# A change to a kernel

A Trainium2 kernel in raw Bass. Each change is traced through the code before it is run; then its result is given, and at the end why.

## The inputs

The reference program's inputs, by name, type and shape:

~~~text
x: float32 [16, 256, 256]
ctx_1024: float32 [16, 256, 256]
L0_attn_W_attn: float32 [256, 768]
L0_attn_b_attn: float32 [768]
L0_attn_W_proj: float32 [256, 256]
L0_attn_b_proj: float32 [256]
L0_xattn_Wq: float32 [256, 1024]
L0_xattn_bq: float32 [1024]
L0_xattn_Wk: float32 [256, 1024]
L0_xattn_bk: float32 [1024]
L0_xattn_Wv: float32 [256, 1024]
L0_xattn_bv: float32 [1024]
L0_xattn_Wo: float32 [1024, 256]
L0_xattn_bo: float32 [256]
L0_ffn_weight_q: int8 [256, 256]
L0_ffn_weight_scale: float32 [256]
L0_ffn_bias: float32 [256]
~~~

## The kernel

This version passes the check below.

~~~python
from contextlib import ExitStack
import numpy as np
import concourse.bass as bass
from concourse import mybir
NB, T, C = 16, 256, 256
P = 128
QT = T // P
KC = C // P
H = 16
D1 = C // H
D2 = 64
N2 = H * D2
SC = P + T
STEPS = 2 * H
SLOTS = 6
EPS = 1e-5
QEPS = 1e-6
ROUND = 12582912.0
BIG = 3.0e38
ROPE_BASE = 10000.0
Q_PARTS = (0, 0, 0, 1, 1, 2)
K_PARTS = (0, 1, 2, 0, 1, 0)
PRODUCTS = ((0, 0), (0, 1), (1, 0))
UNITS = [
    (0, "q0", -1), (1, "k0", -1), (2, "q1", -1), (3, "k1", -1), (7, "o2", -2), (8, "v0", -1),
    (9, "v1", -1), (10, "q2", -1), (11, "xT", 1), (12, "k2", -1), (13, "qq", 1), (14, "q3", -1),
    (15, "xqT", -2), (16, "kk", 1), (17, "ffn", -2), (18, "v2", -1), (19, "vv", 1), (20, "v3", -1),
    (21, "k3", -1), (22, "ctxT", 0), (23, "o1", 0), (29, "x1T", 0),
]
EARLY = ("k0", "v0", "k1", "v1", "k2", "v2", "k3", "v3")
EARLY_STEP = 24
MIDDLE_STEPS = (15, 19)
O2_STEPS = (4, 5, 6, 7)
LOOP_FROM, LOOP_TO = 3, NB - 1
OUT_USES = 2 + H // 2
def there(b):
    return not isinstance(b, int) or 0 <= b < NB
def head_of(i, t):
    if t < 0:
        i, t = i - 1, t + STEPS
    b = i if t < H else i - 1
    if not there(b):
        return None
    if isinstance(i, int) and i == 0:
        count = t
    elif isinstance(i, int) and i == NB:
        count = STEPS * NB - 2 * H + t
    else:
        count = STEPS * i + (t - H)
    return (1, b, t, count) if t < H else (2, b, t - H, count)
def out_use(i, t):
    if t < 0:
        i, t = i - 1, t + STEPS
    if t < H:
        use = t // 8 if isinstance(i, int) and i == 0 else OUT_USES * i + (t // 8 - 8)
        return use, t % 8 == 0, t % 8 == 7
    p = (t - H) // 2
    use = OUT_USES * NB - 8 + p if isinstance(i, int) and i == NB else OUT_USES * i + (p - 6)
    return use, t % 2 == 0, t % 2 == 1
def copy_slot(t):
    t %= STEPS
    return t % 6 if t < 24 else t % 4
def group_of(t):
    size = 4 if t % STEPS < H else 2
    return t - t % size, t - t % size + size
def slot_free(i, t):
    last = max(u for u in range(t - STEPS, t) if copy_slot(u) == copy_slot(t))
    head = head_of(i, group_of(last)[1] - 1)
    return head[3] + 1 if head else 0
def out_parity(t):
    t %= STEPS
    return (t // 8 if t < H else (t - H) // 2) % 2
def units_of(i):
    units = [(step, what, n % 2) for n, (step, what, off) in enumerate(UNITS)
             if there(i + off) and not (isinstance(i, int) and i + off == 0 and what in EARLY)]
    if isinstance(i, int) and i == 0:
        units += [(EARLY_STEP + n, what, (n + 1) % 2) for n, what in enumerate(EARLY)]
        units.sort(key=lambda u: u[0])
    return units
def uses_before(i, what):
    units = units_of(i)
    place = [u[1] for u in units].index(what)
    bank = units[place][2]
    before = [u for j in range(-1, i) for u in units_of(j)] + units[:place]
    return bank, sum(u[2] == bank for u in before)
def bank_use(i, what, back=0):
    if isinstance(i, int):
        body = i - back
        return uses_before(0 if body == 1 and what in EARLY else body, what)
    per_body = len(UNITS) // 2
    bank, first = uses_before(LOOP_FROM - back, what)
    assert uses_before(LOOP_FROM + 1 - back, what) == (bank, first + per_body)
    return bank, per_body * i + (first - per_body * LOOP_FROM)
def units_at(i, t):
    return [what for step, what, _ in units_of(i) if step == t]
def wait(engine, sem, value):
    if isinstance(value, int) and value <= 0:
        return
    engine.wait_ge(sem, value)
def build(nc, x, ctx_in, w_attn, bqk, bqk_swapped, bv1, w_proj, b_proj, wq, bq, wk, bk, wv, bv, wo, bo,
          wf, wf_scale, bf, ident_in, rel_in, mask_in, rope_in, rope_col_in, out):
    f32, f32r, bf16, i8 = mybir.dt.float32, mybir.dt.float32r, mybir.dt.bfloat16, mybir.dt.int8
    ACT = mybir.ActivationFunctionType
    ALU = mybir.AluOpType
    AX = mybir.AxisListType
    start = 2 ** (-2 ** (-(np.log2(H) - 3)))
    slopes = [float(np.float32(start * start ** h)) for h in range(H)]
    with ExitStack() as stack:
        def sb(name, shape, dt=f32):
            return stack.enter_context(nc.sbuf_tensor(name, shape, dt))
        def bank(name):
            return stack.enter_context(nc.psum_tensor(name, [P, 512], f32))
        def sem(name):
            return stack.enter_context(nc.semaphore(name))
        w1_hl = [sb(f"w1_{n}", [P, KC, 3 * C], f32r) for n in "hl"]
        wq_hl = [sb(f"wq_{n}", [P, KC, N2], f32r) for n in "hl"]
        wk_hl = [sb(f"wk_{n}", [P, KC, N2], f32r) for n in "hl"]
        wv_hl = [sb(f"wv_{n}", [P, KC, N2], f32r) for n in "hl"]
        rope_col = sb("rope_col", [P, 2, 4])
        bqk_c = sb("bqk_c", [P, 2, 4])
        bqk_t = sb("bqk_t", [P, 2, 4])
        bqk_r = sb("bqk_r", [P, 4])
        bv1_c = sb("bv1_c", [P, KC])
        wp = sb("wp", [P, KC, C])
        bp_b = sb("bp_b", [P, C])
        bq_c = sb("bq_c", [P, N2 // P])
        bk_c = sb("bk_c", [P, N2 // P])
        bv_c = sb("bv_c", [P, N2 // P])
        wo_s = sb("wo_s", [P, N2 // P, C])
        bo_b = sb("bo_b", [P, C])
        wf_w = sb("wf_w", [P, KC, C // 4], mybir.dt.int32)
        wfT = sb("wfT", [P, KC, C], bf16)
        ws_b = sb("ws_b", [P, C])
        bf_b = sb("bf_b", [P, C])
        ident = sb("ident", [P, P])
        ident_b = sb("ident_b", [P, P], bf16)
        mask1 = sb("mask1", [P, T])
        alibi = sb("alibi", [P, H, T])
        minus_half = sb("minus_half", [P, QT])
        x_in = sb("x_in", [P, QT, C])
        c_in = sb("c_in", [P, QT, C])
        xT_hl = [sb(f"xT_{n}", [P, KC, T], f32r) for n in "hl"]
        qk1 = sb("qk1", [P, 4, T])
        parts = sb("parts", [P, 2, 3, KC, T], bf16)
        q_st = sb("q_st", [SLOTS * D1, H, T], bf16)
        k_st = sb("k_st", [SLOTS * D1, H, T], bf16)
        v1 = sb("v1", [P, QT, H // 2, 64])
        resid1 = sb("resid1", [P, QT, C])
        y1T = sb("y1T", [P, KC, T])
        x1 = sb("x1", [P, QT, C])
        x1T_hl = [sb(f"x1T_{n}", [P, KC, T], f32r) for n in "hl"]
        cT_hl = [sb(f"cT_{n}", [P, KC, T], f32r) for n in "hl"]
        q2 = sb("q2", [P, H // 2, T])
        k2 = sb("k2", [P, H // 2, T])
        v2 = sb("v2", [P, QT, N2])
        y2T = sb("y2T", [P, H // 2, T])
        w1 = alibi[:, 0:6].rearrange("p (k n) t -> p k (n t)", k=KC)
        w1r = alibi[:, 6:10].rearrange("p (k n) t -> p k (n t)", k=KC)
        rope = alibi[:, 10:14].rearrange("p (k n) t -> p k (n t)", k=KC)
        rope_t = y2T[:, 0:4].rearrange("p (k n) t -> p k (n t)", k=KC)
        rel, mask2 = y2T[:, 4], y2T[:, 5]
        wq_raw, wk_raw = (a[:].rearrange("p (k n) t -> p k (n t)", k=KC) for a in (q2, k2))
        wv_raw = v2
        resid2 = sb("resid2", [P, QT, C])
        x2 = sb("x2", [P, QT, C])
        resid3 = x2
        xq = sb("xq", [P, QT, C], bf16)
        xqT = sb("xqT", [P, KC, T], bf16)
        y_out = sb("y_out", [P, QT, C])
        x_div = y_out
        amax = sb("amax", [P, QT])
        x_inv = sb("x_inv", [P, QT])
        x_scale = sb("x_scale", [P, QT])
        ln_t = sb("ln_t", [P, QT, C])
        ln_s = [sb(f"ln_s{n}", [P, QT, 6]) for n in range(3)]
        ln_mv = [sb(f"ln_mv{n}", [P, QT, 2]) for n in range(3)]
        ln_v = [sb(f"ln_v{n}", [P, QT]) for n in range(3)]
        ln_r = [sb(f"ln_r{n}", [P, QT]) for n in range(3)]
        masked = sb("masked", [P, 2, SC])
        neg_max = sb("neg_max", [P, 2, 2])
        probs = sb("probs", [P, 2, SC])
        probsT = sb("probsT", [P, 6, SC])
        sums = sb("sums", [P, 2, H, QT])
        recip_h = sb("recip_h", [P, 2, QT, 8])
        recip = sb("recip", [P, 2, QT, P])
        recipT = recip[:].rearrange("p o q d -> p o (q d)")
        wf_b = probs[:, 0, 0:KC * C // 2].bitcast(bf16).rearrange("p (k c) -> p k c", k=KC)
        parts_dram = nc.dram_tensor("parts_dram", (2, 3, KC, P, T), bf16, kind="Internal").ap()
        score_bank = [bank(f"score_bank{n}") for n in range(2)]
        probsT_bank = [bank(f"probsT_bank{n}") for n in range(2)]
        out_bank = [bank(f"out_bank{n}") for n in range(2)]
        proj_bank = [bank(f"proj_bank{n}") for n in range(2)]
        ident_loaded = sem("ident_loaded")
        loaded_first = sem("loaded_first")
        loaded_rest = sem("loaded_rest")
        tables_loaded = sem("tables_loaded")
        setup_pool = sem("setup_pool")
        setup_dve = sem("setup_dve")
        rotated = sem("rotated")
        wf_turned = sem("wf_turned")
        bias_products = sem("bias_products")
        setup_act = sem("setup_act")
        waited = sem("waited")
        x_loaded = sem("x_loaded")
        c_loaded = sem("c_loaded")
        parts_ready = sem("parts_ready")
        parts_stored = sem("parts_stored")
        stacks_loaded = sem("stacks_loaded")
        resid1_ready = sem("resid1_ready")
        resid2_ready = sem("resid2_ready")
        resid3_ready = sem("resid3_ready")
        scale_steps = sem("scale_steps")
        high_ready = sem("high_ready")
        xT_high = sem("xT_high")
        xq_steps = sem("xq_steps")
        acc_ready = sem("acc_ready")
        ln_steps = [sem(f"ln_steps{n}") for n in range(3)]
        ln_dev = [sem(f"ln_dev{n}") for n in range(3)]
        out_stored = sem("out_stored")
        scores_ready = sem("scores_ready")
        max_ready = sem("max_ready")
        probs_ready = sem("probs_ready")
        turned = sem("turned")
        turned_copied = sem("turned_copied")
        pv_done = sem("pv_done")
        recip_h_ready = sem("recip_h_ready")
        recip_ready = sem("recip_ready")
        out_full = sem("out_full")
        recipT_ready = sem("recipT_ready")
        out_taken = sem("out_taken")
        proj_full = [sem(f"proj_full{n}") for n in range(2)]
        proj_taken = [sem(f"proj_taken{n}") for n in range(2)]
        FIRST_LOADS, TABLE_LOADS, REST_LOADS = 5, 3, 14
        FIRST_SETUP = 7
        SETUP = FIRST_SETUP + 2 + H + 3 + 2
        STACK_LOADS = 2 * SLOTS
        PARTS = 6
        LN_VECTOR = 5
        block = stack.enter_context(nc.Block())
        def bodies(engine, body, after_first=lambda: None):
            body(-1)
            after_first()
            for i in range(LOOP_FROM):
                body(i)
            with engine.Fori(LOOP_FROM, LOOP_TO) as i:
                body(i)
            for i in range(LOOP_TO, NB + 2):
                body(i)
        def wait_alone(engine, sem, value):
            engine.wait_ge(sem, value)
            if not isinstance(value, int):
                engine.sem_inc(waited, 1)
        def wait_taken(engine, i, what, back=0):
            n, before = bank_use(i, what, back)
            wait_alone(engine, proj_taken[n], before + 1)
        def tiles(ap):
            return ap.rearrange("(t p) c -> p t c", p=P)
        @block.sync
        def _(sp):
            sp.dma_start(ident[:], ident_in).then_inc(ident_loaded, 16)
            sp.dma_start(x_in[:], tiles(x[0])).then_inc(x_loaded, 16)
            for loaded, loads in (
                (loaded_first, ((w1, tiles(w_attn)), (rope, rope_in.partition_broadcast(P)))),
                (tables_loaded, ((rel, rel_in), (mask2, mask_in[1]), (mask1[:], mask_in[0]))),
                (loaded_rest, (
                    (bq_c[:], bq), (bk_c[:], bk), (bv1_c[:], bv1), (bv_c[:], bv),
                    (bp_b[:], b_proj.partition_broadcast(P)), (bo_b[:], bo.partition_broadcast(P)),
                    (wf_w[:], tiles(wf)), (wk_raw, tiles(wk)), (wv_raw[:], tiles(wv)), (wq_raw, tiles(wq)),
                    (wp[:], tiles(w_proj)), (wo_s[:], tiles(wo)), (ws_b[:], wf_scale.partition_broadcast(P)),
                    (bf_b[:], bf.partition_broadcast(P)),
                )),
            ):
                for dst, src in loads:
                    sp.dma_start(dst, src).then_inc(loaded, 16)
            def body(i):
                if there(i + 1) and there(i):
                    wait_taken(sp, i, "xT", back=1)
                    sp.wait_ge(resid1_ready, i + 1)
                    sp.dma_start(x_in[:], tiles(x[i + 1])).then_inc(x_loaded, 16)
                if there(i):
                    if there(i - 1):
                        wait_taken(sp, i, "ctxT", back=1)
                    sp.dma_start(c_in[:], tiles(ctx_in[i])).then_inc(c_loaded, 16)
                if there(i + 1):
                    b = i + 1
                    for n, (st, order) in enumerate(((q_st, Q_PARTS), (k_st, K_PARTS))):
                        wait_alone(sp, parts_ready, PARTS * b + 3 * n + 3)
                        if there(i):
                            wait_alone(sp, stacks_loaded, 16 * SLOTS * (2 * b - 1 + n))
                        sp.dma_start(parts_dram[n].rearrange("l c p t -> p (l c) t"),
                                     parts[:, n].rearrange("p l c t -> p (l c) t")).then_inc(parts_stored, 16)
                        wait_alone(sp, parts_stored, 32 * b + 16 * n + 16)
                        if there(i):
                            sp.wait_ge(scores_ready, head_of(i, H - 1)[3] + 1)
                        for s in range(SLOTS):
                            sp.dma_start(
                                st[s * D1:(s + 1) * D1],
                                parts_dram[n, order[s]].rearrange("c (h d) t -> d (c h) t", d=D1),
                            ).then_inc(stacks_loaded, 16)
                if there(i - 2):
                    sp.wait_ge(ln_steps[2], LN_VECTOR * (i - 2) + LN_VECTOR)
                    sp.dma_start(tiles(out[i - 2]), y_out[:]).then_inc(out_stored, 16)
            bodies(sp, body)
            sp.wait_ge(out_stored, 16 * NB + 16)
            sp.wait_ge(parts_stored, 32 * NB)
        @block.gpsimd
        def _(pool):
            pool.sem_inc(out_stored, 16)
            nc.gpsimd.memset(minus_half[:], -0.5)
            nc.gpsimd.memset(v1[:], 0.0).then_inc(setup_pool, 1)
            pool.wait_ge(setup_pool, 1)
            def deviation(n, b):
                wait_alone(pool, ln_steps[n], LN_VECTOR * b + 3)
                nc.gpsimd.tensor_scalar(ln_v[n][:], ln_mv[n][:, :, 1], EPS, None, ALU.add).then_inc(ln_dev[n], 1)
                pool.wait_ge(ln_dev[n], 2 * b + 1)
                nc.gpsimd.tensor_tensor(ln_r[n][:], ln_v[n][:], minus_half[:], ALU.pow).then_inc(ln_dev[n], 1)
            def body(i):
                if there(i - 2):
                    b = i - 2
                    deviation(1, b)
                    pool.wait_ge(xq_steps, 4 * b + 2)
                    nc.gpsimd.tensor_tensor(resid3[:], x2[:], bf_b[:].unsqueeze(1).to_broadcast([P, QT, C]),
                                            ALU.add).then_inc(resid3_ready, 1)
                if there(i - 1):
                    b = i - 1
                    pool.wait_ge(ln_steps[0], LN_VECTOR * b + 5)
                    wait(pool, ln_steps[1], LN_VECTOR * (b - 1) + 1 if there(b - 1) else 0)
                    nc.gpsimd.tensor_tensor(resid2[:], x1[:], bo_b[:].unsqueeze(1).to_broadcast([P, QT, C]),
                                            ALU.add).then_inc(resid2_ready, 1)
                if there(i + 1):
                    b = i + 1
                    for n, what in enumerate(("qq", "kk")):
                        cs = slice(KC * n, KC * n + KC)
                        wait_taken(pool, i, what)
                        nc.gpsimd.tensor_tensor(qk1[:, cs], qk1[:, cs], parts[:, n, 0], ALU.subtract
                                                ).then_inc(parts_ready, 1)
                        pool.wait_ge(parts_ready, PARTS * b + 3 * n + 2)
                        nc.gpsimd.tensor_tensor(parts[:, n, 2], qk1[:, cs], parts[:, n, 1], ALU.subtract
                                                ).then_inc(parts_ready, 1)
                if there(i - 2):
                    deviation(2, i - 2)
                if there(i):
                    deviation(0, i)
                if there(i + 1):
                    b = i + 1
                    if there(i):
                        pool.wait_ge(ln_steps[0], LN_VECTOR * i + 1)
                    else:
                        pool.wait_ge(setup_dve, SETUP)
                    pool.wait_ge(x_loaded, 16 * b + 16)
                    nc.gpsimd.tensor_tensor(resid1[:], x_in[:], bp_b[:].unsqueeze(1).to_broadcast([P, QT, C]),
                                            ALU.add).then_inc(resid1_ready, 1)
            bodies(pool, body, lambda: pool.wait_ge(loaded_rest, 16 * REST_LOADS))
        @block.scalar
        def _(act):
            for dst, src in ((rope_col[:], rope_col_in), (bqk_c[:, 0], bqk), (bqk_c[:, 1], bqk_swapped)):
                act.dma_start(dst, src).then_inc(loaded_first, 16)
            act.wait_ge(loaded_first, 16 * FIRST_LOADS)
            for n in range(2):
                act.wait_ge(setup_dve, 3 + n)
                nc.scalar.copy(w1_hl[0][:, :, n * C:(n + 1) * C], w1r[:, :, n * C:(n + 1) * C]).then_inc(setup_act, 1)
            nc.scalar.copy(w1_hl[0][:, :, 2 * C:], w1[:, :, 2 * C:]).then_inc(setup_act, 1)
            def rest_of_setup():
                act.wait_ge(loaded_rest, 16 * REST_LOADS)
                for (high, _), raw in ((wk_hl, wk_raw), (wv_hl, wv_raw[:]), (wq_hl, wq_raw)):
                    nc.scalar.copy(high[:], raw).then_inc(setup_act, 1)
                act.wait_ge(wf_turned, 1)
                nc.scalar.copy(wfT[:], score_bank[0][:].bitcast(bf16)[:, 0:KC * C].rearrange("p (k o) -> p k o", k=KC)
                               ).then_inc(setup_act, 1)
            def unit(i, what):
                bank_n, before = bank_use(i, what)
                full, taken = proj_full[bank_n], proj_taken[bank_n]
                pb = proj_bank[bank_n]
                if what == "xT":
                    act.wait_ge(full, before + 1)
                    nc.scalar.copy(xT_hl[0][:], pb[:].rearrange("p (k t) -> p k t", k=KC)).then_inc(xT_high, 1)
                elif what == "vv":
                    act.wait_ge(full, before + 1)
                    for q in range(QT):
                        dst = v1[:, q].rearrange("p j (a d) -> p j a d", d=D1)[:, :, 0:4:3, :]
                        done = nc.scalar.copy(
                            dst, pb[:, q * C:(q + 1) * C].rearrange("p (j e d) -> p j e d", e=2, d=D1))
                    done.then_inc(taken, 1)
                elif what[0] == "v":
                    n = int(what[1])
                    lo = 512 * (n // 2)
                    act.wait_ge(full, before + 1)
                    nc.scalar.copy(v2[:, n % 2, lo:lo + 512], pb[:]).then_inc(taken, 1)
                elif what in ("qq", "kk"):
                    n, c0 = (0, 0) if what == "qq" else (1, KC)
                    act.wait_ge(full, before + 1)
                    if there(i):
                        wait_alone(act, parts_stored, 32 * (i + 1))
                    for dst in (qk1[:, c0:c0 + KC], parts[:, n, 0]):
                        for c in range(KC):
                            done = nc.scalar.activation(dst[:, c], pb[:, c * T:(c + 1) * T], ACT.Identity,
                                                        bias=bqk_r[:, c0 + c:c0 + c + 1])
                    done.then_inc(taken, 1)
                elif what in ("ctxT", "x1T"):
                    act.wait_ge(full, before + 1)
                    dst = cT_hl[0] if what == "ctxT" else x1T_hl[0]
                    nc.scalar.copy(dst[:], pb[:].rearrange("p (k t) -> p k t", k=KC)).then_inc(high_ready, 1)
                elif what == "xqT":
                    act.wait_ge(full, before + 1)
                    nc.scalar.copy(xqT[:], pb[:].bitcast(bf16)[:, 0:KC * T].rearrange("p (k t) -> p k t", k=KC)
                                   ).then_inc(taken, 1)
                elif what[0] in "qk":
                    dst, bias = (q2, bq_c) if what[0] == "q" else (k2, bk_c)
                    act.wait_ge(full, before + 1)
                    for n in range(2):
                        p = 2 * int(what[1]) + n
                        done = nc.scalar.activation(dst[:, p], pb[:, n * T:(n + 1) * T], ACT.Identity,
                                                    bias=bias[:, p:p + 1])
                    done.then_inc(taken, 1)
            def body(i):
                for t in range(STEPS):
                    if head := head_of(i, t):
                        kind, _, h, n = head
                        act.wait_ge(max_ready, n + 1)
                        wait(act, turned, n - 1)
                        for q, (lo, hi) in enumerate(((0, P), (P, SC))):
                            done = nc.scalar.activation(probs[:, t % 2, lo:hi], masked[:, t % 2, lo:hi], ACT.Exp,
                                                        bias=neg_max[:, t % 2, q:q + 1], scale=-1.0,
                                                        accum_out=sums[:, kind - 1, h, q:q + 1])
                        done.then_inc(probs_ready, 1)
                    if head := head_of(i, t - 2):
                        use, _, last = out_use(i, t - 2)
                        if last:
                            heads, o = 8 if head[0] == 1 else 2, out_parity(t - 2)
                            act.wait_ge(recip_h_ready, use + 1)
                            wait(act, out_taken, use - 1)
                            nc.scalar.copy(
                                recip[:, o].rearrange("p q (h d) -> p q h d", h=heads),
                                recip_h[:, o, :, 0:heads].unsqueeze(3).to_broadcast([P, QT, heads, P // heads]),
                            ).then_inc(recip_ready, 1)
                    if head_of(i, t - 4):
                        use, _, last = out_use(i, t - 4)
                        if last:
                            act.wait_ge(out_full, use + 1)
                            o = out_parity(t - 4)
                            nc.scalar.copy(recipT[:, o], out_bank[o][:, T:2 * T]).then_inc(recipT_ready, 1)
                    for what in units_at(i, t):
                        unit(i, what)
                    if t in MIDDLE_STEPS and there(i + 1):
                        n = MIDDLE_STEPS.index(t)
                        cs = slice(KC * n, KC * n + KC)
                        wait_alone(act, parts_ready, PARTS * (i + 1) + 3 * n + 1)
                        nc.scalar.copy(parts[:, n, 1], qk1[:, cs]).then_inc(parts_ready, 1)
            bodies(act, body, rest_of_setup)
        @block.vector
        def _(dve):
            dve.wait_ge(setup_pool, 1)
            dve.wait_ge(loaded_first, 16 * FIRST_LOADS)
            nc.vector.tensor_tensor(bqk_t[:], bqk_c[:], rope_col[:], ALU.mult).then_inc(setup_dve, 1)
            dve.wait_ge(setup_dve, 1)
            nc.vector.tensor_tensor(bqk_r[:], bqk_t[:, 0], bqk_t[:, 1], ALU.add).then_inc(setup_dve, 1)
            for n in range(2):
                cs = slice(n * C, (n + 1) * C)
                for k in range(KC):
                    pair = w1[:, k, cs].rearrange("p (c two) -> p c two", two=2)
                    sin = rope[:, 1, cs].rearrange("p (c two) -> p c two", two=2)
                    dst = rope_t[:, k, cs].rearrange("p (c two) -> p c two", two=2)
                    for e in range(2):
                        nc.vector.tensor_tensor(dst[:, :, e], pair[:, :, 1 - e], sin[:, :, e], ALU.mult)
                    done = nc.vector.tensor_tensor(w1r[:, k, cs], w1[:, k, cs], rope[:, 0, cs], ALU.mult)
                done.then_inc(rotated, 1)
                dve.wait_ge(rotated, n + 1)
                nc.vector.tensor_tensor(w1r[:, :, cs], w1r[:, :, cs], rope_t[:, :, cs], ALU.add).then_inc(setup_dve, 1)
            for n, src in enumerate((w1r[:, :, 0:C], w1r[:, :, C:], w1[:, :, 2 * C:])):
                dve.wait_ge(setup_act, 1 + n)
                if n < 2:
                    dve.wait_ge(setup_dve, 3 + n)
                nc.vector.tensor_tensor(w1_hl[1][:, :, n * C:(n + 1) * C], src,
                                        w1_hl[0][:, :, n * C:(n + 1) * C].bitcast(f32),
                                        ALU.subtract).then_inc(setup_dve, 1)
            def rest_of_setup():
                dve.wait_ge(tables_loaded, 16 * TABLE_LOADS)
                dve.wait_ge(setup_dve, FIRST_SETUP)
                for h in range(H):
                    nc.vector.scalar_tensor_tensor(alibi[:, h], rel, 8.0 * slopes[h], mask2,
                                                   ALU.mult, ALU.add).then_inc(setup_dve, 1)
                dve.wait_ge(loaded_rest, 16 * REST_LOADS)
                nc.vector.tensor_copy(ident_b[:], ident[:]).then_inc(setup_dve, 1)
                nc.vector.tensor_copy(wf_b, wf_w[:].bitcast(i8)).then_inc(setup_dve, 1)
                for n, ((high, low), raw) in enumerate(((wk_hl, wk_raw), (wv_hl, wv_raw[:]), (wq_hl, wq_raw))):
                    dve.wait_ge(setup_act, 4 + n)
                    nc.vector.tensor_tensor(low[:], raw, high[:].bitcast(f32), ALU.subtract).then_inc(setup_dve, 1)
                dve.wait_ge(bias_products, 1)
                for n, dst in enumerate((bp_b, bo_b)):
                    nc.vector.tensor_tensor(dst[:], dst[:], out_bank[n][:, 0:C], ALU.add).then_inc(setup_dve, 1)
                dve.wait_ge(setup_dve, SETUP)
            def norm_statistics(n, b):
                for q in range(QT):
                    done = nc.vector.bn_stats(ln_s[n][:, q], ln_t[:, q])
                done.then_inc(ln_steps[n], 1)
            def norm_moments(n, b):
                wait_alone(dve, ln_steps[n], LN_VECTOR * b + 1)
                for q in range(QT):
                    nc.vector.bn_aggr(ln_mv[n][:, q], ln_s[n][:, q]).then_inc(ln_steps[n], 1)
            def norm_apply(n, b, dst):
                dve.wait_ge(ln_dev[n], 2 * b + 2)
                for q in range(QT):
                    nc.vector.tensor_scalar(dst[:, q], ln_t[:, q], ln_mv[n][:, q, 0:1], ln_r[n][:, q:q + 1],
                                            ALU.subtract, ALU.mult).then_inc(ln_steps[n], 1)
            def unit(i, what):
                bank_n, before = bank_use(i, what)
                full, taken = proj_full[bank_n], proj_taken[bank_n]
                pb = proj_bank[bank_n]
                halves = pb[:].rearrange("p (q c) -> p q c", q=QT)
                if what == "xT":
                    dve.wait_ge(xT_high, i + 2)
                    nc.vector.tensor_tensor(xT_hl[1][:], halves, xT_hl[0][:].bitcast(f32), ALU.subtract
                                            ).then_inc(taken, 1)
                elif what in ("ctxT", "x1T"):
                    high, low = cT_hl if what == "ctxT" else x1T_hl
                    dve.wait_ge(high_ready, 2 * i + (1 if what == "ctxT" else 2))
                    nc.vector.tensor_tensor(low[:], halves, high[:].bitcast(f32), ALU.subtract).then_inc(taken, 1)
                elif what in ("o1", "o2"):
                    n, b, resid, resid_ready = ((0, i, resid1, resid1_ready) if what == "o1" else
                                                (1, i - 2, resid2, resid2_ready))
                    last, of = (2, i - 2) if what == "o1" else (0, i - 1) if there(i - 1) else (2, i - 3)
                    if there(of):
                        wait_alone(dve, ln_steps[last], LN_VECTOR * of + LN_VECTOR)
                    dve.wait_ge(full, before + 1)
                    dve.wait_ge(resid_ready, b + 1)
                    nc.vector.tensor_tensor(ln_t[:], halves, resid[:], ALU.add).then_inc(taken, 1)
                elif what == "ffn":
                    b = i - 2
                    wait_alone(dve, ln_steps[1], LN_VECTOR * b + LN_VECTOR)
                    dve.wait_ge(full, before + 1)
                    for q in range(QT):
                        done = nc.vector.scalar_tensor_tensor(ln_t[:, q], halves[:, q], x_scale[:, q:q + 1], ws_b[:],
                                                              ALU.mult, ALU.mult)
                    done.then_inc(taken, 1)
            def row_scales(b):
                s = scale_steps
                dve.wait_ge(ln_steps[1], LN_VECTOR * b + 5)
                nc.vector.tensor_reduce(amax[:], x2[:], AX.X, ALU.max, apply_absolute_value=True).then_inc(s, 1)
                dve.wait_ge(s, 3 * b + 1)
                nc.vector.tensor_scalar(x_scale[:], amax[:], QEPS, 1.0 / 127.0, ALU.max, ALU.mult).then_inc(s, 1)
                dve.wait_ge(s, 3 * b + 2)
                nc.vector.reciprocal(x_inv[:], x_scale[:]).then_inc(s, 1)
            def divide(b):
                dve.wait_ge(scale_steps, 3 * b + 3)
                dve.wait_ge(out_stored, 16 * b + 16)
                for q in range(QT):
                    nc.vector.tensor_scalar(x_div[:, q], x2[:, q], x_inv[:, q:q + 1], ROUND, ALU.mult, ALU.add
                                            ).then_inc(xq_steps, 1)
            def quantise(b):
                dve.wait_ge(xq_steps, 4 * b + 2)
                nc.vector.tensor_scalar(x_div[:], x_div[:], ROUND, -128.0, ALU.subtract, ALU.max).then_inc(xq_steps, 1)
                dve.wait_ge(xq_steps, 4 * b + 3)
                nc.vector.tensor_scalar(xq[:], x_div[:], 127.0, None, ALU.min).then_inc(xq_steps, 1)
            def body(i):
                for t in range(STEPS):
                    if head := head_of(i, t):
                        kind, _, h, n = head
                        wait(dve, probs_ready, n - 1)
                        wait_alone(dve, scores_ready, n + 1)
                        for q, (lo, hi) in enumerate(((0, P), (P, SC))):
                            done = nc.vector.tensor_tensor_reduce(
                                out=masked[:, t % 2, lo:hi], in0=score_bank[t % 2][:, lo:hi],
                                in1=(mask1 if kind == 1 else alibi[:, h])[:, T - (hi - lo):T],
                                scale=-0.25 if kind == 1 else -0.125, scalar=BIG, op0=ALU.add, op1=ALU.min,
                                accum_out=neg_max[:, t % 2, q:q + 1])
                        done.then_inc(max_ready, 1)
                    if head := head_of(i, t - 2):
                        kind, _, h, n = head
                        dve.wait_ge(turned, n + 1)
                        wait(dve, pv_done, slot_free(i, t - 2))
                        nc.vector.tensor_copy(probsT[:, copy_slot(t - 2)], probsT_bank[t % 2][:, 0:SC]).then_inc(turned_copied, 1)
                        if out_use(i, t - 2)[2]:
                            heads = 8 if kind == 1 else 2
                            of = sums[:, kind - 1, h + 1 - heads:h + 1]
                            dst = recip_h[:, out_parity(t - 2), :, 0:heads]
                            if kind == 1:
                                nc.vector.reciprocal(dst.rearrange("p q (j e) -> p q j e", e=2),
                                                     of.rearrange("p (e j) q -> p q j e", e=2)
                                                     ).then_inc(recip_h_ready, 1)
                            else:
                                nc.vector.reciprocal(dst, of.rearrange("p h q -> p q h")).then_inc(recip_h_ready, 1)
                    if head := head_of(i, t - 5):
                        kind, _, h, n = head
                        use, _, last = out_use(i, t - 5)
                        if last:
                            dve.wait_ge(recipT_ready, use + 1)
                            o = out_parity(t - 5)
                            dst = y1T[:, h // 8] if kind == 1 else y2T[:, h // 2]
                            nc.vector.tensor_tensor(dst, out_bank[o][:, 0:T], recipT[:, o], ALU.mult
                                                    ).then_inc(out_taken, 1)
                    for what in ([u for u in units_at(i, t - 1) if u in ("xT", "ctxT", "x1T")]
                                 + [u for u in units_at(i, t) if u not in ("xT", "ctxT", "x1T")]):
                        unit(i, what)
                    if there(i - 2):
                        b = i - 2
                        if t == 8:
                            wait_taken(dve, i, "o2")
                            norm_statistics(1, b)
                        if t == 9:
                            norm_moments(1, b)
                        if t == 10:
                            norm_apply(1, b, x2)
                        if t == 11:
                            row_scales(b)
                        if t == 12:
                            divide(b)
                        if t == 13:
                            quantise(b)
                        if t == 18:
                            wait_taken(dve, i, "ffn")
                            dve.wait_ge(resid3_ready, b + 1)
                            nc.vector.tensor_tensor(ln_t[:], ln_t[:], resid3[:], ALU.add).then_inc(acc_ready, 1)
                        if t == 19:
                            dve.wait_ge(acc_ready, b + 1)
                            norm_statistics(2, b)
                        if t == 20:
                            norm_moments(2, b)
                        if t == 22:
                            norm_apply(2, b, y_out)
                    if there(i):
                        if t == 24:
                            wait_taken(dve, i, "o1")
                            norm_statistics(0, i)
                        if t == 25:
                            norm_moments(0, i)
                        if t == 27:
                            if there(i - 1):
                                dve.wait_ge(resid2_ready, i)
                            norm_apply(0, i, x1)
            bodies(dve, body, rest_of_setup)
        @block.tensor
        def _(pe):
            pe.wait_ge(ident_loaded, 16)
            pe.wait_ge(setup_pool, 1)
            def rest_of_setup():
                pe.wait_ge(loaded_rest, 16 * REST_LOADS)
                for ob, bias, w, chunks in ((out_bank[0], bv1_c, wp, KC), (out_bank[1], bv_c, wo_s, N2 // P)):
                    for k in range(chunks):
                        done = nc.tensor.matmul(ob[:, 0:C], bias[:, k:k + 1].to_broadcast([P, P]), w[:, k],
                                                start=(k == 0), stop=(k == chunks - 1))
                done.then_inc(bias_products, 1)
                pe.wait_ge(setup_dve, FIRST_SETUP + H + 2)
                turned_w = score_bank[0][:].bitcast(bf16)
                for k in range(KC):
                    for o in range(KC):
                        done = nc.tensor.transpose(turned_w[:, k * C + o * P:k * C + (o + 1) * P],
                                                   wf_b[:, o, k * P:(k + 1) * P], ident_b[:])
                done.then_inc(wf_turned, 1)
                pe.wait_ge(setup_act, 7)
                pe.wait_ge(setup_dve, SETUP)
            def turn(pb, src):
                for k in range(KC):
                    for q in range(QT):
                        done = nc.tensor.transpose(pb[:, k * T + q * P:k * T + (q + 1) * P],
                                                   src[:, q, k * P:(k + 1) * P], ident[:])
                return done
            def by_channel(pb, n, w_hl, col, src_hl):
                steps = [(k, w, s) for k in range(KC) for w, s in PRODUCTS]
                for m, (k, w, s) in enumerate(steps):
                    done = nc.tensor.matmul(pb[:, n * T:(n + 1) * T], w_hl[w][:, k, col:col + P], src_hl[s][:, k],
                                            start=(m == 0), stop=(m == len(steps) - 1))
                return done
            def by_token(out_ap, src_hl, q, w_hl, lo, hi):
                steps = [(k, w, s) for k in range(KC) for w, s in PRODUCTS]
                for m, (k, w, s) in enumerate(steps):
                    done = nc.tensor.matmul(out_ap, src_hl[s][:, k, q * P:(q + 1) * P], w_hl[w][:, k, lo:hi],
                                            start=(m == 0), stop=(m == len(steps) - 1))
                return done
            def by_token_whole(out_ap, srcT, q, w, chunks):
                for k in range(chunks):
                    done = nc.tensor.matmul(out_ap, srcT[:, k, q * P:(q + 1) * P], w[:, k],
                                            start=(k == 0), stop=(k == chunks - 1))
                return done
            def unit(i, what):
                if what == "o2":
                    return
                bank_n, before = bank_use(i, what)
                pb = proj_bank[bank_n]
                wait(pe, proj_taken[bank_n], before)
                def operand(of, back=0):
                    if bank_use(i, of, back)[0] != bank_n:
                        wait_taken(pe, i, of, back)
                if what == "xT":
                    pe.wait_ge(x_loaded, 16 * (i + 1) + 16)
                    done = turn(pb, x_in)
                elif what in ("qq", "kk"):
                    operand("xT")
                    if not there(i):
                        pe.wait_ge(setup_dve, 5 if what == "qq" else 6)
                    for c in range(KC):
                        done = by_channel(pb, c, w1_hl, (0 if what == "qq" else C) + c * P, xT_hl)
                elif what == "vv":
                    if not there(i):
                        pe.wait_ge(setup_dve, FIRST_SETUP)
                    for q in range(QT):
                        done = by_token(pb[:, q * C:(q + 1) * C], xT_hl, q, w1_hl, 2 * C, 3 * C)
                elif what == "o1":
                    pe.wait_ge(out_taken, out_use(i, H - 1)[0] + 1)
                    for q in range(QT):
                        done = by_token_whole(pb[:, q * C:(q + 1) * C], y1T, q, wp, KC)
                elif what == "ctxT":
                    pe.wait_ge(c_loaded, 16 * i + 16)
                    done = turn(pb, c_in)
                elif what == "x1T":
                    pe.wait_ge(ln_steps[0], LN_VECTOR * i + 5)
                    done = turn(pb, x1)
                elif what[0] in "qk":
                    if what == "q0":
                        operand("x1T", back=1)
                    if what == "k0":
                        operand("ctxT", back=0 if isinstance(i, int) and i == 0 else 1)
                    for n in range(2):
                        p = 2 * int(what[1]) + n
                        w_hl, src_hl = (wq_hl, x1T_hl) if what[0] == "q" else (wk_hl, cT_hl)
                        done = by_channel(pb, n, w_hl, p * P, src_hl)
                elif what[0] == "v":
                    n = int(what[1])
                    lo = 512 * (n // 2)
                    done = by_token(pb[:], cT_hl, n % 2, wv_hl, lo, lo + 512)
                elif what == "xqT":
                    pe.wait_ge(xq_steps, 4 * (i - 2) + 4)
                    pbh = pb[:].bitcast(bf16)
                    for k in range(KC):
                        for q in range(QT):
                            done = nc.tensor.transpose(pbh[:, k * T + q * P:k * T + (q + 1) * P],
                                                       xq[:, q, k * P:(k + 1) * P], ident_b[:])
                elif what == "ffn":
                    operand("xqT")
                    for q in range(QT):
                        done = by_token_whole(pb[:, q * C:(q + 1) * C], xqT, q, wfT, KC)
                done.then_inc(proj_full[bank_n], 1)
            def o2_piece(i, m):
                bank_n, before = bank_use(i, "o2")
                q, half, chunks = m // 2, m % 2, N2 // P // 2
                if m == 0:
                    wait(pe, proj_taken[bank_n], before)
                    pe.wait_ge(out_taken, out_use(i, -1 - H // 2)[0] + 1)
                if m == 1:
                    pe.wait_ge(out_taken, out_use(i, -1)[0] + 1)
                for k in range(half * chunks, (half + 1) * chunks):
                    done = nc.tensor.matmul(proj_bank[bank_n][:, q * C:(q + 1) * C], y2T[:, k, q * P:(q + 1) * P],
                                            wo_s[:, k], start=(k == 0), stop=(k == N2 // P - 1))
                if m == len(O2_STEPS) - 1:
                    done.then_inc(proj_full[bank_n], 1)
            def scores(i, t):
                kind, b, h, n = head_of(i, t)
                sbk = score_bank[t % 2]
                wait(pe, max_ready, n - 1)
                if h == 0 and kind == 1:
                    pe.wait_ge(stacks_loaded, 16 * STACK_LOADS * b + 16 * STACK_LOADS)
                if kind == 2 and h % 4 == 0:
                    wait_taken(pe, i, f"q{h // 4}")
                    wait_taken(pe, i, f"k{h // 4}")
                for q, (lo, hi) in enumerate(((0, P), (P, SC))):
                    if kind == 1:
                        lhsT, rhs = q_st[:, h, q * P:(q + 1) * P], k_st[:, h, 0:hi - lo]
                    else:
                        r = D2 * (h % 2)
                        lhsT, rhs = q2[r:r + D2, h // 2, q * P:(q + 1) * P], k2[r:r + D2, h // 2, 0:hi - lo]
                    done = nc.tensor.matmul(sbk[:, lo:hi], lhsT, rhs, start=True, stop=True)
                done.then_inc(scores_ready, 1)
            def turn_probs(n, s):
                pe.wait_ge(probs_ready, n + 1)
                wait(pe, turned_copied, n - 1)
                for c in range(3):
                    done = nc.tensor.transpose(probsT_bank[s][:, c * P:(c + 1) * P],
                                               probs[:, s, c * P:(c + 1) * P], ident[:])
                done.then_inc(turned, 1)
            def times_v(i, t):
                kind, b, h, n = head_of(i, t)
                use, first, _ = out_use(i, t)
                ob = out_bank[out_parity(t)]
                size = 4 if kind == 1 else 2
                pe.wait_ge(turned_copied, n + size)
                if first:
                    wait(pe, out_taken, use - 1)
                if kind == 1 and h == 0:
                    wait_taken(pe, i, "vv", back=1)
                if kind == 2 and h % 8 == 0:
                    wait_taken(pe, i, f"v{h // 4}")
                    wait_taken(pe, i, f"v{h // 4 + 1}")
                for kt, (lo, plo, phi) in enumerate(((0, 0, T), (P, T, SC))):
                    for g in range(h, h + size):
                        if kind == 1:
                            j, e = g % 4, g % 8 // 4
                            r, m, opens, closes = 32 * j, 32, e == 0, e == 1
                            v = v1[:, kt, g // 8 * 4 + j, 32 * e:32 * e + 32]
                        else:
                            r, m, opens, closes = D2 * (g % 2), D2, True, True
                            v = v2[:, kt, g * D2:(g + 1) * D2]
                        done = nc.tensor.matmul(ob[r:r + m, lo:T], v, probsT[:, copy_slot(t + g - h), plo:phi],
                                                start=opens and kt == 0, stop=closes and kt == 1,
                                                skip_group_check=True)
                done.then_inc(pv_done, size)
            def turn_recip(i, t):
                use, _, last = out_use(i, t)
                if last:
                    pe.wait_ge(recip_ready, use + 1)
                    ob = out_bank[out_parity(t)]
                    for q in range(QT):
                        done = nc.tensor.transpose(ob[:, T + q * P:T + (q + 1) * P], recip[:, out_parity(t), q],
                                                   ident[:])
                    done.then_inc(out_full, 1)
            def body(i):
                for t in range(STEPS):
                    if head_of(i, t):
                        scores(i, t)
                    if head := head_of(i, t - 2):
                        turn_probs(head[3], t % 2)
                    first, end = group_of(t - 4)
                    if end == t - 3 and head_of(i, first):
                        times_v(i, first)
                    if head_of(i, t - 4):
                        turn_recip(i, t - 4)
                    if t in O2_STEPS and there(i - 2):
                        o2_piece(i, O2_STEPS.index(t))
                    for what in units_at(i, t):
                        unit(i, what)
            bodies(pe, body, rest_of_setup)
_OUT = ((NB, T, C), "float32")
def constants():
    rows = np.arange(P, dtype=np.float32)[:, None]
    rel = ((rows + P) - np.arange(T, dtype=np.float32)[None, :]).astype(np.float32)
    mask = np.stack([np.where(rel >= 0, 0, -1e30), np.where(rel >= 0, 0, -8e9)]).astype(np.float32)
    theta = (1.0 / np.float32(ROPE_BASE) ** (np.arange(0, D1, 2, dtype=np.float32) / np.float32(D1))).astype(np.float32)
    ang = (np.arange(H, dtype=np.float32)[:, None] * theta[None, :]).astype(np.float32)
    cos = np.repeat(np.cos(ang), 2, 1).reshape(C)
    sin = np.stack([-np.sin(ang), np.sin(ang)], -1).reshape(C)
    rope = np.stack([np.tile(cos, 2), np.tile(sin, 2)]).astype(np.float32)
    rope_col = np.stack([np.tile(v.reshape(KC, P).T, (1, 2)) for v in (cos, sin)], 1).astype(np.float32)
    return {"ident": np.eye(P, dtype=np.float32), "rel": rel, "mask": mask,
            "rope": rope, "rope_col": np.ascontiguousarray(rope_col)}
def kernel(**inputs):
    import concourse.bacc as bacc
    from concourse.bass_utils import run_bass_kernel_spmd as run
    a = {k: np.asarray(v) for k, v in inputs.items()}
    b_attn = a["L0_attn_b_attn"]
    def shared_rows(v, axis):
        shape = v.shape[:axis] + (H // 8, 2, 4, D1) + v.shape[axis + 1:]
        return np.swapaxes(v.reshape(shape), axis + 1, axis + 2).reshape(v.shape)
    w_attn = a["L0_attn_W_attn"]
    const = constants()
    arrays = {
        "x": a["x"], "ctx": a["ctx_1024"], "w_attn": np.concatenate([w_attn[:, :2 * C], shared_rows(w_attn[:, 2 * C:], 1)], 1),
        "bqk": b_attn[:2 * C].reshape(4, P).T,
        "bqk_swapped": b_attn[:2 * C].reshape(C, 2)[:, ::-1].reshape(4, P).T,
        "bv1": shared_rows(b_attn[2 * C:], 0).reshape(-1, P).T, "w_proj": shared_rows(a["L0_attn_W_proj"], 0), "b_proj": a["L0_attn_b_proj"],
        "wq": a["L0_xattn_Wq"], "bq": a["L0_xattn_bq"].reshape(-1, P).T,
        "wk": a["L0_xattn_Wk"], "bk": a["L0_xattn_bk"].reshape(-1, P).T,
        "wv": a["L0_xattn_Wv"], "bv": a["L0_xattn_bv"].reshape(-1, P).T, "wo": a["L0_xattn_Wo"], "bo": a["L0_xattn_bo"],
        "wf": np.ascontiguousarray(a["L0_ffn_weight_q"]).view(np.int32), "wf_scale": a["L0_ffn_weight_scale"], "bf": a["L0_ffn_bias"],
        "ident": const["ident"], "rel": const["rel"], "mask": const["mask"],
        "rope": const["rope"], "rope_col": const["rope_col"],
    }
    nc = bacc.Bacc("TRN2", target_bir_lowering=False, num_devices=1)
    args = []
    for name in arrays:
        arrays[name] = np.ascontiguousarray(arrays[name])
        args.append(nc.dram_tensor(f"in_{name}", arrays[name].shape, mybir.dt.from_np(arrays[name].dtype),
                                   kind="ExternalInput").ap())
    args.append(nc.dram_tensor("out", _OUT[0], mybir.dt.float32, kind="ExternalOutput").ap())
    build(nc, *args)
    r = run(nc, [{f"in_{name}": v for name, v in arrays.items()}], core_ids=[0])
    return r.results[0]["out"]
~~~

## The check

Each version is built for the chip and then run in the instruction-level simulator with its race detector on. The run must end, and the outputs must be finite and agree with the reference within bounds. A version can fail by a data race, a semaphore race, a deadlock, NaN or inf, wrong values, a read of memory that it has not written, or a refusal by the build. The simulator fills memory that was never written with NaN and refuses most reads of bytes that still belong to an earlier tile. The race detector takes semaphore waits and drains, with what follows from them, as order. Queue order serves between TensorE's matmuls and transposes, except in the row-tile case below; on another engine it does not order a compute instruction's write after an earlier compute instruction's read, whatever the distance. It also counts as data races, when nothing orders them, two engines on one PSUM bank and 32-partition quadrant, reads included; two matmuls from different row tiles of one tiling mode into one bank and quadrant; and two Pool instructions in which different Q7 cores both read or both write the same 16 partitions, the cores being counted from each operand's start partition. A wait on an engine's compute instruction covers its earlier compute instructions. Most reads of SBUF or PSUM bytes last written under another tensor's name are refused, padding included.

## Change 1, to the kernel above

~~~diff
--- before.py
+++ after.py
@@ -29,7 +29,7 @@
 ]
 EARLY = ("k0", "v0", "k1", "v1", "k2", "v2", "k3", "v3")
 EARLY_STEP = 24
-MIDDLE_STEPS = (15, 19)
+MIDDLE_STEPS = (16, 19)
 O2_STEPS = (4, 5, 6, 7)
 LOOP_FROM, LOOP_TO = 3, NB - 1
 OUT_USES = 2 + H // 2
@@ -156,7 +156,7 @@
         y2T = sb("y2T", [P, H // 2, T])
         w1 = alibi[:, 0:6].rearrange("p (k n) t -> p k (n t)", k=KC)
         w1r = alibi[:, 6:10].rearrange("p (k n) t -> p k (n t)", k=KC)
-        rope = alibi[:, 10:14].rearrange("p (k n) t -> p k (n t)", k=KC)
+        rope = alibi[:, 10:12]
         rope_t = y2T[:, 0:4].rearrange("p (k n) t -> p k (n t)", k=KC)
         rel, mask2 = y2T[:, 4], y2T[:, 5]
         wq_raw, wk_raw = (a[:].rearrange("p (k n) t -> p k (n t)", k=KC) for a in (q2, k2))
@@ -204,7 +204,7 @@
         x_loaded = sem("x_loaded")
         c_loaded = sem("c_loaded")
         parts_ready = sem("parts_ready")
-        parts_stored = sem("parts_stored")
+        parts_stored = [sem(f"parts_stored_{n}") for n in "qk"]
         stacks_loaded = sem("stacks_loaded")
         resid1_ready = sem("resid1_ready")
         resid2_ready = sem("resid2_ready")
@@ -283,13 +283,14 @@
                     sp.dma_start(c_in[:], tiles(ctx_in[i])).then_inc(c_loaded, 16)
                 if there(i + 1):
                     b = i + 1
-                    for n, (st, order) in enumerate(((q_st, Q_PARTS), (k_st, K_PARTS))):
+                    for n in range(2):
                         wait_alone(sp, parts_ready, PARTS * b + 3 * n + 3)
                         if there(i):
-                            wait_alone(sp, stacks_loaded, 16 * SLOTS * (2 * b - 1 + n))
+                            wait_alone(sp, stacks_loaded, 16 * SLOTS * 2 * b)
                         sp.dma_start(parts_dram[n].rearrange("l c p t -> p (l c) t"),
-                                     parts[:, n].rearrange("p l c t -> p (l c) t")).then_inc(parts_stored, 16)
-                        wait_alone(sp, parts_stored, 32 * b + 16 * n + 16)
+                                     parts[:, n].rearrange("p l c t -> p (l c) t")).then_inc(parts_stored[n], 16)
+                    for n, (st, order) in enumerate(((q_st, Q_PARTS), (k_st, K_PARTS))):
+                        wait_alone(sp, parts_stored[n], 16 * b + 16)
                         if there(i):
                             sp.wait_ge(scores_ready, head_of(i, H - 1)[3] + 1)
                         for s in range(SLOTS):
@@ -302,7 +303,8 @@
                     sp.dma_start(tiles(out[i - 2]), y_out[:]).then_inc(out_stored, 16)
             bodies(sp, body)
             sp.wait_ge(out_stored, 16 * NB + 16)
-            sp.wait_ge(parts_stored, 32 * NB)
+            for stored in parts_stored:
+                sp.wait_ge(stored, 16 * NB)
         @block.gpsimd
         def _(pool):
             pool.sem_inc(out_stored, 16)
@@ -390,7 +392,7 @@
                     n, c0 = (0, 0) if what == "qq" else (1, KC)
                     act.wait_ge(full, before + 1)
                     if there(i):
-                        wait_alone(act, parts_stored, 32 * (i + 1))
+                        wait_alone(act, parts_stored[n], 16 * (i + 1))
                     for dst in (qk1[:, c0:c0 + KC], parts[:, n, 0]):
                         for c in range(KC):
                             done = nc.scalar.activation(dst[:, c], pb[:, c * T:(c + 1) * T], ACT.Identity,
@@ -458,11 +460,11 @@
                 cs = slice(n * C, (n + 1) * C)
                 for k in range(KC):
                     pair = w1[:, k, cs].rearrange("p (c two) -> p c two", two=2)
-                    sin = rope[:, 1, cs].rearrange("p (c two) -> p c two", two=2)
+                    sin = rope[:, 1].rearrange("p (c two) -> p c two", two=2)
                     dst = rope_t[:, k, cs].rearrange("p (c two) -> p c two", two=2)
                     for e in range(2):
                         nc.vector.tensor_tensor(dst[:, :, e], pair[:, :, 1 - e], sin[:, :, e], ALU.mult)
-                    done = nc.vector.tensor_tensor(w1r[:, k, cs], w1[:, k, cs], rope[:, 0, cs], ALU.mult)
+                    done = nc.vector.tensor_tensor(w1r[:, k, cs], w1[:, k, cs], rope[:, 0], ALU.mult)
                 done.then_inc(rotated, 1)
                 dve.wait_ge(rotated, n + 1)
                 nc.vector.tensor_tensor(w1r[:, :, cs], w1r[:, :, cs], rope_t[:, :, cs], ALU.add).then_inc(setup_dve, 1)
@@ -826,7 +828,7 @@
     ang = (np.arange(H, dtype=np.float32)[:, None] * theta[None, :]).astype(np.float32)
     cos = np.repeat(np.cos(ang), 2, 1).reshape(C)
     sin = np.stack([-np.sin(ang), np.sin(ang)], -1).reshape(C)
-    rope = np.stack([np.tile(cos, 2), np.tile(sin, 2)]).astype(np.float32)
+    rope = np.stack([cos, sin]).astype(np.float32)
     rope_col = np.stack([np.tile(v.reshape(KC, P).T, (1, 2)) for v in (cos, sin)], 1).astype(np.float32)
     return {"ident": np.eye(P, dtype=np.float32), "rel": rel, "mask": mask,
             "rope": rope, "rope_col": np.ascontiguousarray(rope_col)}
~~~

### Trace

1. The diff, in order.
 - `MIDDLE_STEPS` goes from (15, 19) to (16, 19): the ScalarE copy `parts[:, 0, 1] <- qk1[:, 0:2]` and its `parts_ready` increment move by one step.
 - `rope` shrinks from `alibi[:, 10:14]` viewed [P, 2, 512] to `alibi[:, 10:12]`, [P, 2, 256].
 - `parts_stored` becomes two semaphores.
 - Sync: both stores are issued first, then both groups of stack loads. The `stacks_loaded` wait becomes 192*b for both.
 - The final sync wait is split in two.
 - ScalarE `qq`/`kk` wait on `parts_stored[n]` for 16*(i+1).
 - DVE setup reads `rope[:, 1]` and `rope[:, 0]` without `cs`.
 - The host `rope` becomes [2, 256].

2. Middle step, place in the ScalarE stream. At t=16 the order is head exp, reciprocal work, `for what in units_at(i, t)`, which gives `kk`, then the middle copy n=0. Can `kk` on ScalarE need that copy? `kk` waits for `full` from PE and `parts_stored[1] >= 16*(i+1)`, the k store of batch i, issued in body i-1. PE's `kk` needs `xT_hl`, the weights and the bank taken. None of these needs `parts_ready` of batch i+1. The copy itself waits for 6*(i+1)+1, which Pool gives after `wait_taken(pool, i, "qq")`. Pool's earlier waits on other engines in the body are on `ln_steps[1]` (DVE t=9), `xq_steps` (t=12) and `ln_steps[0]` of batch i-1. All precede t=16. No cycle.

3. Order on `parts_ready` for b=1 (i=0). Pool qq subtract gives 7, the ScalarE copy 8, Pool 9, Pool kk subtract 10, the ScalarE copy at t=19 11, Pool 12. Pool issues its kk subtract only after its own wait for 8, so no increment can stand in for the ScalarE copy at 16. Having `kk` taken before that copy changes nothing, because Pool walks n=0 then n=1. The same numbers hold in the loop, 6*(i+1)+k. For b=0 (body -1) they are 1 to 6, and `units_of(-1)` has xT, qq, kk and vv, so both middle steps have their data. At i=15, `there(16)` is false and the step is skipped.

4. Data of the moved copy. It reads `qk1[:, 0:2]` after Pool's in-place subtract (wait for 6b+1). `kk` in between writes `qk1[:, 2:4]` and `parts[:, 1, 0]`, which are other bytes. Closed.

5. `qq` wait, ScalarE t=13. It formerly needed 32*(i+1), both stores of batch i. Now `parts_stored[0] >= 16*(i+1)`. It overwrites `qk1[:, 0:2]` and `parts[:, 0, 0]`. The last old readers are Pool's second subtract of batch i, n=0, and the q store. The q store was issued after `parts_ready >= 6*i+3`, which covers that subtract, and the wait covers the store. Does anything under `qq` touch n=1 bytes? `dst` is limited to `c0:c0+KC` and `parts[:, n, 0]`. The lost k-store wait is regained at `kk` by `parts_stored[1]`, whose store waited for 6*i+6. Later writes to `parts[:, n, 1]` and `parts[:, n, 2]` follow through taken and Pool. Closed.

6. Could another increment meet these waits? `parts_stored[0]` has one 16-step DMA per batch. The q store of batch i+1 waits for 6*(i+1)+3, which needs Pool after ScalarE's `qq`, itself behind ScalarE's own wait. So when ScalarE waits for 16*(i+1), at most that many increments are issued. The same holds for k. Sync waits for 16*b+16 of a semaphore with exactly b+1 stores issued. The Trainium skill's DMA page warns about two DMAs in flight sharing one semaphore; the split puts the two concurrent stores on separate ones.

7. `parts_dram` overwrite. Batch b's stores replace DRAM that the stack loads of batch b-1 read. Issued loads by then: 12*b, so 192*b. The new wait `16 * SLOTS * 2 * b` is 192*b: b=1 gives 192, b=15 gives 2880. It is the full count, so both q and k loads have landed before either store. The old q wait, 96*(2b-1), was weaker. For b=0, `there(-1)` is false and there are no earlier readers.

8. Stack loads. q loads follow `wait_alone(sp, parts_stored[0], 16*b+16)`, k loads follow `parts_stored[1]`, so each reads DRAM that is fully written. The `scores_ready` wait for head 15 of batch i still stands before each group, so `q_st` and `k_st` are not replaced under PE. Twelve loads per batch remain, matching `STACK_LOADS` = 12 in PE's wait for 192*b+192.

9. Deadlock through sync. The q loads now wait additionally for `parts_ready >= 6b+6`, from ScalarE t=19 and Pool in body i. Do those need batch b's stacks? Heads up to t=19 of body i use batch i's stacks and kind-2 tiles; batch i+1's stacks are needed at step 0 of body i+1. ScalarE `kk` in body i needs only the k store of batch i. `x_in` and `c_in` loads come ahead of this part in the body, and the old sync stream also held the later `out` store behind 6b+6. No cycle.

10. Final waits: 16 stores each for b=0..15, value 256 = 16*NB on each semaphore. The list is iterated correctly, and no use of `parts_stored` as a single semaphore remains. The named semaphores count 47 now, below the 256 on the core, of which some are reserved.

11. Rope shapes. Host `cos` is [256], `sin` is [256]; the stack is [2, 256]. The broadcast is [128, 2, 256], and `alibi[:, 10:12]` is [128, 2, 256]. `rope[:, 1]` is [128, 256] and splits into [128, 128, 2]; `pair` and `dst` from `cs` of width 256 give the same. `rope[:, 0]` matches `w1[:, k, cs]`.

12. Rope values. Old `np.tile(cos, 2)` had columns 0..255 equal to 256..511, so slice n=0 and n=1 both equal the new row. `rope_col` is built from unchanged `cos` and `sin`.

13. Rope bytes. `alibi[:, 12:14]` is now unwritten during setup. Readers then: `w1` is 0:6, `w1r` 6:10, `rope` 10:12. Later `scalar_tensor_tensor(alibi[:, h], ...)` writes every h in 0..15 before kind-2 heads read, and DVE waits for `setup_dve >= FIRST_SETUP` first, past the last rope read. The load count for `loaded_first` stays at 5. All names remain views of `alibi`. Operands are SBUF float32 tiles from partition 0, as before in kind. Closed.

14. Forecast. The riskiest new access is ScalarE's `qq` write, which no longer has a wait of its own for the k store of the previous batch; `wait_alone(act, parts_stored[n], 16 * (i + 1))` together with the n-separated bytes closes it. The wait of 192*b closes the DRAM reuse. No fault was found, so a pass is expected.

Verdict before the run: it passes the check (chance of passing: 94 in 100).

### Result

The version passed the check.

## Why change 1 passed

A near version failed with a semaphore race:

~~~text
SemaphoreRace: SP (I-78) waits for semaphore $114 parts_stored >= 16, which can be met by SP (I-74) (incremented it to 16) and also by SP (I-76) (incremented it to 32): on hardware the wait may pass after either.
~~~

From that version to this one (the hunks that bear on the fault; 4 others are left out):

~~~diff
--- before.py
+++ after.py
@@ -205,5 +205,5 @@
         c_loaded = sem("c_loaded")
         parts_ready = sem("parts_ready")
-        parts_stored = sem("parts_stored")
+        parts_stored = [sem(f"parts_stored_{n}") for n in "qk"]
         stacks_loaded = sem("stacks_loaded")
         resid1_ready = sem("resid1_ready")
@@ -289,7 +289,7 @@
                             wait_alone(sp, stacks_loaded, 16 * SLOTS * 2 * b)
                         sp.dma_start(parts_dram[n].rearrange("l c p t -> p (l c) t"),
-                                     parts[:, n].rearrange("p l c t -> p (l c) t")).then_inc(parts_stored, 16)
+                                     parts[:, n].rearrange("p l c t -> p (l c) t")).then_inc(parts_stored[n], 16)
                     for n, (st, order) in enumerate(((q_st, Q_PARTS), (k_st, K_PARTS))):
-                        wait_alone(sp, parts_stored, 32 * b + 16 * n + 16)
+                        wait_alone(sp, parts_stored[n], 16 * b + 16)
                         if there(i):
                             sp.wait_ge(scores_ready, head_of(i, H - 1)[3] + 1)
@@ -392,5 +393,5 @@
                     act.wait_ge(full, before + 1)
                     if there(i):
-                        wait_alone(act, parts_stored, 32 * (i + 1))
+                        wait_alone(act, parts_stored[n], 16 * (i + 1))
                     for dst in (qk1[:, c0:c0 + KC], parts[:, n, 0]):
                         for c in range(KC):
~~~

The place most easily broken is the start of the stack loads, because change 1 issues both `parts_dram` stores before either group of loads. The near version had that order with one semaphore. For b=0, `wait_alone(sp, parts_stored, 32 * b + 16 * n + 16)` with n=0 asked for 16 while two DMAs of 16 each were in flight. The message names that wait (I-78, >= 16) and both increments, I-74 to 16 and I-76 to 32. These are the q and the k store of batch 0, since only the two stores increment `parts_stored`.

The rule comes from the message and from the Trainium skill's DMA page: completion is not in issue order, and two DMAs in flight on one semaphore can fill each other's count. The q loads could then read `parts_dram[0]` before it had landed.

Here `then_inc(parts_stored[n], 16)` and `wait_alone(sp, parts_stored[n], 16 * b + 16)` leave only b+1 stores that can make the count. In the kernel before the change, the q wait stood between the two stores, so the k store was not yet issued.

ScalarE's `wait_alone(act, parts_stored[n], 16 * (i + 1))` covers the store that reads the bytes `qq` or `kk` overwrites. The next store of that n waits on later `parts_ready` counts, so it cannot meet that wait.

The trace in hindsight. The forecast was right. Step 6 decided it: one store per batch on each semaphore, b+1 issued when sync waits for 16*b+16, with the DMA page's warning on shared semaphores applied to the two concurrent stores. Step 5 closed the companion risk, that `qq` no longer waits for the k store, by showing that it touches only n=0 bytes. Step 7's 192*b also recounts: 12 loads of 16 per batch, 2880 at b=15. The count of 47 semaphores holds. The result settles the doubts about deadlock in steps 2 and 9 for the simulator; the order of completion on a chip was not run and rests on the DMA page.

To carry over. When a change issues a second DMA before the wait for the first, check whether both increment one semaphore. A wait for less than the full total of the DMAs in flight then does not prove that either has landed in full, and a wait for one of them alone needs a semaphore of its own.
